# A change to a kernel

A Trainium2 kernel in raw Bass. Each change is traced through the code before it is run; then its result is given, and at the end why.

## The inputs

From the reference program:

~~~python
kernel_name = 'mk_cond_resid_d1_seqx_r2_8d1098'
_drawn_inputs = setup_inputs
def setup_inputs(seed: int=0):
    np.random.seed(seed)
    _w = jnp.asarray
    def _rec_inputs():
        import jax
        import jax.numpy as jnp
        _rk = jax.random.key(seed)
        x = -0.0003929 + 0.9999 * jax.random.normal(jax.random.fold_in(_rk, 1), (64, 128, 2048), jnp.float32)
        _lenS = 128 - jax.random.randint(jax.random.fold_in(_rk, 7), (64,), 0, max(1, 128 // 4) + 1, jnp.int32)
        _lenS2 = 128 - jax.random.randint(jax.random.fold_in(_rk, 8), (64,), 0, max(1, 128 // 4) + 1, jnp.int32)
        itok_B_8_3872 = jax.random.randint(jax.random.fold_in(_rk, 11), (64,), 8, 3873, jnp.int32)
        return (x, itok_B_8_3872)
    x, itok_B_8_3872 = _rec_inputs()
    def _L0_cond_setup():
        import math
        import jax, jax.numpy as jnp
        import numpy as np
        H, N, B, L = (128, 64, 16, 2048)
        DT_MIN, DT_MAX = (0.001, 0.1)
        def _get_kernel(log_dt, C, log_A_real, A_imag, length):
            Cc = C[..., 0] + 1j * C[..., 1]
            dt = jnp.exp(log_dt)
            A = -jnp.exp(log_A_real) + 1j * A_imag
            dtA = A * dt[:, None]
            P = dtA[:, :, None] * jnp.arange(length, dtype=jnp.float32)
            Cs = Cc * (jnp.exp(dtA) - 1.0) / A
            K = 2.0 * jnp.einsum('hn,hnl->hl', Cs, jnp.exp(P)).real
            return K
        key = jax.random.key(seed)
        ks = jax.random.split(key, 6)
        u = jax.random.normal(ks[0], (B, H, L), dtype=jnp.float32)
        length = jax.random.randint(ks[1], (B,), 0, L)
        log_dt = jax.random.uniform(ks[2], (H,), dtype=jnp.float32) * (math.log(DT_MAX) - math.log(DT_MIN)) + math.log(DT_MIN)
        C = jax.random.normal(ks[3], (H, N, 2), dtype=jnp.float32)
        log_A_real = jnp.log(0.5 * jnp.ones((H, N), dtype=jnp.float32))
        A_imag = math.pi * jnp.broadcast_to(jnp.arange(N, dtype=jnp.float32), (H, N))
        D = jax.random.normal(ks[4], (H,), dtype=jnp.float32)
        return {'u': u, 'length': length, 'log_dt': log_dt, 'C': C, 'log_A_real': log_A_real, 'A_imag': A_imag, 'D': D}
    _L0_cond_all = _L0_cond_setup()
    _L0_cond_in = {k: v for k, v in _L0_cond_all.items() if k in ('log_dt', 'C', 'log_A_real', 'A_imag', 'D')}
    del _L0_cond_all
    return {'x': x, 'itok_B_8_3872': itok_B_8_3872, 'L0_cond_log_dt': _L0_cond_in['log_dt'], 'L0_cond_C': _L0_cond_in['C'], 'L0_cond_log_A_real': _L0_cond_in['log_A_real'], 'L0_cond_A_imag': _L0_cond_in['A_imag'], 'L0_cond_D': _L0_cond_in['D']}
def setup_inputs(seed=0):
    import zlib
    import numpy as np
    out = dict(_drawn_inputs(seed))
    spreads = {'L0_cond_log_A_real': (-0.6931471824645996, 0.2)}
    factors = {}
    for name, (base, spread) in spreads.items():
        noise = np.random.default_rng([zlib.crc32(name.encode()), seed]).standard_normal(out[name].shape)
        drawn = base * np.exp(spread * noise) if base else spread * noise
        out[name] = jnp.asarray(drawn.astype(out[name].dtype))
    for name, factor in factors.items():
        out[name] = (out[name] * factor).astype(out[name].dtype)
    return out
~~~

## The kernel

This version passes the check below. Parts that the changes do not touch are left out, as marked.

~~~python
import math
from contextlib import ExitStack
import concourse.bass as bass
from concourse import mybir
ALU = mybir.AluOpType
ACT = mybir.ActivationFunctionType
F32 = mybir.dt.float32
F32R = mybir.dt.float32r
I32 = mybir.dt.int32
B, H, L, N = 64, 128, 2048, 64
P = 128
BLK = 128
CHUNK = 2 * BLK
HALF = L // 2
CPH = HALF // CHUNK
NC = 2 * CPH
SQ = 16
SLOTS = 6
GROUPS = H // SLOTS
KROW = 384
PAD = BLK - 1
POWERS = [2 ** k for k in range(11)]
NPOW = len(POWERS)
# ... lines 24 to 29 stand in the diff
STEPS = [("R", 0), ("R", 1),
         ("B1", 12), ("B2", 12), ("X1", 12), ("X2", 12), ("Y1", 12), ("Y2", 12),
         ("B1", 8), ("B2", 8), ("X1", 8), ("X2", 8), ("Y1", 8), ("Y2", 8),
         ("Y1", 0), ("Y1", 4), ("Y2", 0), ("Y2", 4),
# ... lines 34 to 40 left out
WARM, WARM_K = 16, 6
ROUND = 1.5 * 2.0 ** 23
def s4d_kernel(nc, x, length, log_dt, C, log_A_real, A_imag, D, out):
    ctx = ExitStack()
    with ctx:
        def sb(name, shape, dt=F32):
            return ctx.enter_context(nc.sbuf_tensor(name, shape, dt))
        def sem(name):
            return ctx.enter_context(nc.semaphore(name))
        krows = nc.dram_tensor("krows", [H, KROW], F32)
# ... lines 51 to 53 left out
        dvec = sb("dvec", [P, SQ])
        pw = sb("pw", [P, NPOW])
# ... lines 56 to 59 left out
        wide = sb("wide", [P, 3 * NPOW * N])
        em1 = sb("em1", [P, N])
        small = sb("small", [P, 7, N])
        lre_flat = sb("lre", [P, NPOW * N])
        lim_flat = sb("lim", [P, NPOW * N])
        NXY = sb("NXY", [P, SQ, 2, 3, N])
        mag_flat = sb("mag", [P, NPOW * N])
        NR = sb("NR", [P, 2, 3, 2, N])
        sgn = sb("sgn", [P, 2])
        ksb = sb("ksb", [P, SQ, P])
        ident = sb("ident", [P, P])
        W1 = sb("W1", [P, 2, H, SQ])
        W2 = sb("W2", [P, 2, SQ, H])
        B1 = sb("B1", [P, H, SQ])
        B2 = sb("B2", [P, H, SQ])
        q1 = sb("q1", [P, NPOW * N])
        q2 = sb("q2", [P, NPOW * N])
# ... lines 77 to 83 stand in the diff
        xs = [xall[:, i, :] for i in range(SLOTS)]
        room = sb("room", [P, 8, NC * B])
        uhi = [sb(f"uhi{i}", [P, NC * B], F32R) for i in range(3)]
        ulo = [sb(f"ulo{i}", [P, NC * B], F32R) for i in range(3)]
        uod = [sb("uod0", [P, NC * B]), room[:, 4], sb("uod2", [P, NC * B])]
        turned = [room[:, 2 + i, 0:EVERY].rearrange("p (j b) -> p j b", b=B) for i in range(2)]
        mid = [sb(f"mid{i}", [P, 3, B]) for i in range(2)]
        zhi = [sb(f"zhi{i}", [P, NC * B], F32R) for i in range(2)]
        zlo = [sb(f"zlo{i}", [P, NC * B], F32R) for i in range(2)]
# ... lines 93 to 95 left out
        tw1, tw2 = (room[:, i].rearrange("p (a b c) -> p a b c", a=2, b=SQ) for i in (5, 6))
        pf = [sb("pf0", [P, 2, CHUNK]), room[:, 7].rearrange("p (a q) -> p a q", a=2)]
        fhi = [sb(f"fhi{i}", [P, CHUNK], F32R) for i in range(2)]
        flo = [sb(f"flo{i}", [P, CHUNK], F32R) for i in range(2)]
        traw = [sb(f"traw{i}", [P, CHUNK]) for i in range(2)]
        thi = [sb(f"thi{i}", [P, CHUNK], F32R) for i in range(2)]
        tlo = [sb(f"tlo{i}", [P, CHUNK], F32R) for i in range(2)]
        npn = NPOW * N
# ... lines 104 to 106 left out
        lre = view(lre_flat[:])
        NB = room[:].rearrange("p s t -> p (s t)").rearrange("p (i c n) -> p i c n", i=SQ, n=N)
        mag = view(mag_flat[:])
        sn, sh = (view(ksb[:].rearrange("p g t -> p (g t)"), q * npn) for q in range(2))
        cs = view(wide, npn)
        bsel = NXY[:].rearrange("p i t c n -> p (i t c n)")[:, 0:H * SQ].rearrange("p (h i) -> p h i", i=SQ)
        nb_temps = [xall[:, 4 + q // 2, q % 2 * (HALF // 2):(q % 2 + 1) * (HALF // 2)] for q in range(4)]
        ang, lim = view(wide), view(lim_flat[:])
# ... lines 115 to 117 left out
        xt = [bank("xt_even"), bank("xt_odd")]
        vb = [bank(f"v{i}") for i in range(2)]
        yb = [[bank(f"y{i}{k}") for k in range(2)] for i in range(2)]
        pro = [vb[0], vb[1], yb[0][0], yb[0][1], yb[1][0]]
        k_banks = [vb[1], yb[0][0], yb[1][0], yb[0][0], yb[1][0]]
        b0 = yb[1][1][:, CHUNK:CHUNK + 2 * SQ].rearrange("p (w b) -> p w b", w=2)
        turns = yb[1][1][:, 0:2 * 4 * N].rearrange("p (c k n) -> p c k n", c=2, n=N)
        l1r, norm, g_re, g_im, t1, t2, t3 = (small[:, i, :] for i in range(7))
# ... lines 126 to 137 left out
        s_lam = sem("s_lam")
        s_ex0 = sem("s_ex0")
        s_norm = sem("s_norm")
# ... lines 141 to 159 left out
        s_xini = sem("s_xini")
# ... lines 161 to 171 left out
        s_x = [sem(f"s_x{i}") for i in range(SLOTS)]
        s_out = [sem(f"s_out{i}") for i in range(SLOTS)]
# ... lines 174 to 189 left out
        s_y = sem("s_y")
        s_uhi = sem("s_uhi")
        s_ulo = sem("s_ulo")
        s_uod = sem("s_uod")
        s_zhi = sem("s_zhi")
        s_zlo = sem("s_zlo")
# ... lines 196 to 202 left out
        s_pred = sem("s_pred")
        s_pf = sem("s_pf")
        x_v = x.rearrange("b h (m f t) -> h f b m t", f=2, t=CHUNK)
        o_v = out.rearrange("b h (m f t) -> h f b m t", f=2, t=CHUNK)
# ... lines 207 to 220 left out
        def chan(g, j):
            return g * SLOTS + j
        def chunks(t):
            return t[:, 0:NC * B].rearrange("p (c b) -> p c b", b=B)
        def exists(g, j, d):
            return not isinstance(g, int) or 0 <= chan(g, j) + d < H
        def level(eng, link, table, turn, temps, k):
            m = 2 ** k
            old, new = slice(SQ - m, SQ), slice(SQ - 2 * m, SQ - m)
# ... lines 230 to 237 left out
            eng.tensor_tensor(rc, re, c, ALU.mult)
            eng.tensor_tensor(is_, im, s, ALU.mult)
            eng.tensor_tensor(rs, re, s, ALU.mult)
            link(eng.tensor_tensor(ic, im, c, ALU.mult))
            eng.tensor_tensor(re_new, rc, is_, ALU.subtract)
            return eng.tensor_tensor(im_new, rs, ic, ALU.add)
        def filled(eng, t):
            eng.wait_ge(s_fill[t % BANKS], t // BANKS + 1)
        def four(t):
            name, i = STEPS[t]
            if name == "R":
                return pro[t % BANKS][:, 0:3 * H].rearrange("p (k h) -> p k h", h=H)
            if name in ROWS:
                return pro[t % BANKS][:].rearrange("p (h i) -> p h i", i=4)
            return pro[t % BANKS][:].rearrange("p (i h) -> p i h", h=H)
# ... lines 253 to 257 left out
                return {"B1": B1[:], "B2": B2[:], "X1": W1[:, 0], "Y1": W1[:, 1]}[name][:, :, i:i + 4]
            return W2[:, 1 if name == "Y2" else 0, i:i + 4, :]
        def sign(t):
            return {("R", 1): sgn[:, 1:2]}.get(STEPS[t], sgn[:, 0:1] if STEPS[t][0] in SIGNED else None)
# ... lines 262 to 267 stand in the diff
        block = ctx.enter_context(nc.Block())
        @block.sync
        def _(sp):
            sp.dma_start(prm[:, 0:1], log_dt.rearrange("(h a) -> h a", a=1)).then_inc(s_prm, 16)
            sp.dma_start(prm[:, 1:1 + N], log_A_real).then_inc(s_prm, 16)
            sp.dma_start(cin[:], C.rearrange("h n c -> h (n c)")).then_inc(s_ca, 16)
            sp.dma_start(aim[:], A_imag).then_inc(s_ca, 16)
            for f in range(2):
                sp.dma_start(ilen[f * B:(f + 1) * B, :], length.rearrange("(b a) -> b a", a=1)).then_inc(s_len, 16)
            def load_x(g, j):
# ... lines 278 to 287 stand in the diff
                sp.dma_start(traw[j % 2][:], src).then_inc(s_t[j % 2], 16)
            def store_k(c, g, done):
                dst = bass.AP(krows.ap().tensor, (8 * g[0] + c) * KROW, [[SQ, SQ], [8 * KROW, len(g)], [1, SQ]])
                sp.dma_start(dst, ksb[c * SQ:(c + 1) * SQ, g[0]:g[-1] + 1, c * SQ:(c + 1) * SQ]).then_inc(done, 16)
            for j in range(4):
                load_x(0, j)
            sp.wait_ge(s_pool0, 1)
            sp.dma_start(dvec[SQ - 1:P:SQ, :], D.rearrange("(g c) -> c g", c=8),
                         allow_slow_non_contiguous=True).then_inc(s_d, 16)
            sp.dma_start(krows.ap()[:, CHUNK:CHUNK + PAD], zpad[:]).then_inc(s_kz, 16)
            sp.wait_ge(s_nb, 3)
            for j in range(4, SLOTS):
                load_x(0, j)
            sp.wait_ge(s_kfin, 1)
            for c in range(2):
                store_k(c, range(0, 1), s_kd_first)
            sp.wait_ge(s_kz, 16)
            sp.wait_ge(s_kd_first, 16 * 2)
            for j in range(2):
                load_t(0, j)
            tables_placed(sp)
            sp.dma_start(bsel[0:N], B1[0:N]).then_inc(s_bsel, 16)
            sp.dma_start(bsel[N:P], B2[N:P]).then_inc(s_bsel, 16)
            for c in range(2, 8):
                store_k(c, range(0, 1), s_kd_eight)
            sp.wait_ge(s_kd_eight, 16 * 6)
            def slot(g, j):
                h = chan(g, j)
                start = isinstance(g, int) and g == 0
                early = isinstance(g, int) and g < 2
                if exists(g, j, 3) and not (start and j + 3 < SLOTS):
                    if exists(g, j, -3):
                        sp.wait_ge(s_out[(j + 3) % SLOTS], 32 * on(g, j, 3)[0])
                    load_x(*on(g, j, 3))
                if early and 2 <= h <= 5:
                    sp.wait_ge(s_kfin, 2)
                    for c in range(2 * h - 4, 2 * h - 2):
                        store_k(c, range(1, 5), s_kd_next)
                if early and h == 6:
                    sp.wait_ge(s_kd_next, 16 * 8)
                if early and 6 <= h <= 9:
                    sp.wait_ge(s_kfin, 3)
                    for c in range(2 * h - 12, 2 * h - 10):
                        store_k(c, range(5, SQ), s_kd_rest)
                if early and h == 10:
                    sp.wait_ge(s_kd_rest, 16 * 8)
                if exists(g, j, 2):
                    sp.wait_ge(s_intra, h + 1)
                    load_t(*on(g, j, 2))
                if exists(g, j, -1):
# ... lines 338 to 349 stand in the diff
            def link(ins):
                done[0] += 1
                ins.then_inc(s_gp, 1)
                pool.wait_ge(s_gp, done[0])
# ... lines 354 to 357 left out
            link(pool.iota(mask[0:B, :], pattern=[[2 * CHUNK, CPH], [1, CHUNK]], base=0, channel_multiplier=0))
            link(pool.iota(mask[B:P, :], pattern=[[2 * CHUNK, CPH], [1, CHUNK]], base=CHUNK, channel_multiplier=0))
# ... lines 360 to 364 left out
            for k in range(NPOW):
# ... lines 366 to 369 left out
            pool.wait_ge(s_ex0, 1)
            pool.wait_ge(s_ca, 16 * 2)
            c_re = cin[:].rearrange("p (n c) -> p c n", c=2)[:, 0, :]
# ... lines 373 to 380 stand in the diff
            link(pool.tensor_tensor(t3, c_im, ar, ALU.mult))
            link(pool.tensor_tensor(g_im, c_re, ai, ALU.mult))
            link(pool.tensor_tensor(g_im, g_im, t3, ALU.add))
# ... lines 384 to 386 left out
            pool.tensor_scalar(dvec[:], dvec[:], 1.0, None, ALU.add).then_inc(s_d, 1)
            pool.wait_ge(s_norm, 2)
            pool.tensor_tensor(g_re, g_re, norm, ALU.mult).then_inc(s_g, 1)
            pool.tensor_tensor(g_im, g_im, norm, ALU.mult).then_inc(s_g, 1)
            pool.memset(NB[:, SQ - 1, 1, :], 1.0)
            link(pool.memset(NB[:, SQ - 1, 2, :], 0.0))
            pool.wait_ge(s_lam, 1)
            fine = [(lre[:, k], lim[:, k]) for k in range(4)]
# ... lines 395 to 400 left out
            late = slice(0, SQ // 2)
# ... lines 402 to 404 left out
            pool.tensor_copy(NXY[:, late, 0, 2, :], NXY[:, late, 0, 0, :]).then_inc(s_xdup, 1)
            for n in range(2):
                part = mask[:, n * 512:(n + 1) * 512]
                pool.tensor_scalar(part, part, flen[:, 0:1], None, ALU.is_lt).then_inc(s_mask, 1)
            tables_placed(pool)
            def f_low(g, j):
                pool.wait_ge(s_fhi, chan(g, j) + 1)
                if exists(g, j, -2):
                    pool.wait_ge(s_y, 2 * chan(g, j) - 2)
                pool.tensor_tensor(flo[j % 2][:], pf[j % 2][:, 1, ::-1], fhi[j % 2][:].bitcast(F32),
                                   ALU.subtract).then_inc(s_flo, 1)
            def t_low(g, j):
                pool.wait_ge(s_thi, chan(g, j) + 1)
                pool.tensor_tensor(tlo[j % 2][:], traw[j % 2][:, ::-1], thi[j % 2][:].bitcast(F32),
                                   ALU.subtract).then_inc(s_tlo, 1)
            def channel(g, j):
# ... lines 421 to 429 left out
                if exists(g, j, -2):
                    f_low(*on(g, j, -2))
                    if not exists(g, j, -3):
# ... lines 433 to 438 left out
                if exists(g, j, -2) and exists(g, j, -3):
                    t_low(*on(g, j, -2))
            groups(pool, lambda g, j: channel(g, j) if exists(g, j, -1) else None)
            for h in (H - 2, H - 1):
                f_low(h // SLOTS, h % SLOTS)
                t_low(h // SLOTS, h % SLOTS)
        @block.scalar
        def _(act):
            def copy(dst, src):
                return act.activation(dst, src, ACT.Copy)
            def x_high(g, j):
                act.wait_ge(s_tr, 2 * chan(g, j) + 1)
                copy(uhi[j % 3][:], xt[0][:]).then_inc(s_uhi, 1)
            def x_odd(g, j):
                act.wait_ge(s_tr, 2 * chan(g, j) + 2)
                copy(uod[j % 3][:], xt[1][:]).then_inc(s_uod, 1)
# ... lines 455 to 464 left out
            act.wait_ge(s_angles, 1)
            flat = ang.rearrange("p k n -> p (k n)")
            act.activation(q1[:], flat, ACT.Identity, bias=rnd[:, 0:1],
# ... lines 468 to 475 stand in the diff
            act.activation(sn_flat, flat, ACT.Sin).then_inc(s_sin, 1)
            act.wait_ge(s_sin, 1)
            act.activation(sh_flat, sh_flat, ACT.Square, scale=math.sqrt(2.0)).then_inc(s_sin, 1)
            act.wait_ge(s_sin, 3)
# ... lines 480 to 489 stand in the diff
            def take(first, last):
                for t in range(STEPS.index(first), STEPS.index(last) + 1):
                    if t not in BY_VECTOR:
                        filled(act, t)
                        if sign(t) is None:
                            copy(place(t), four(t)).then_inc(s_free[t % BANKS], 1)
                        else:
                            act.activation(place(t), four(t), ACT.Copy, scale=sign(t)).then_inc(s_free[t % BANKS], 1)
            def double_b(i):
                copy(NB[:, i, 0::3, :], NB[:, i, 1:3, :]).then_inc(s_bdup, 1)
            def double_xy(i, table):
                copy(NXY[:, i, table, 2, :], NXY[:, i, table, 0, :]).then_inc(s_xydup, 1)
            take(("R", 0), ("R", 1))
            both = slice(0, 2)
            act.wait_ge(s_nb, 1)
            double_b(slice(12, 16))
            act.wait_ge(s_nxy, 1)
            double_xy(slice(12, 16), both)
# ... lines 508 to 510 left out
            double_b(slice(8, 12))
            take(("X2", 12), ("Y2", 12))
            act.wait_ge(s_nxy, 2)
            double_xy(slice(8, 12), both)
            take(("B1", 8), ("Y1", 8))
            act.wait_ge(s_nxy, 3)
            double_xy(slice(0, SQ // 2), 1)
# ... lines 518 to 521 left out
            copy(b0[:, 0], B1[:, 0, :])
            copy(b0[:, 1], B2[:, 0, :]).then_inc(s_b0, 1)
# ... lines 524 to 527 left out
            copy(k_all, k_bank).then_inc(s_kz0, 1)
            act.wait_ge(s_kz0, 1)
            at_zero = [t.rearrange("p g (c i) -> p g c i", i=SQ)[:, 0, :, SQ - 1] for t in (k_all, k_bank)]
            act.activation(at_zero[0], at_zero[1], ACT.Identity, bias=dvec[:, 0:1]).then_inc(s_kfin, 1)
            def k_copy(k):
                act.wait_ge(s_kfill, k + 1)
                copy(*k_part(k)).then_inc(s_ksb, 1)
            def e_high(g, j):
                act.wait_ge(s_et, chan(g, j) + 1)
                copy(ehi[j % 2][:], e_bank(j)[:, 0:P]).then_inc(s_ehi, 1)
            def e_odd(g, j):
                copy(eod[j % 2][:], e_bank(j)[:, P:2 * P]).then_inc(s_eod, 1)
            def f_high(g, j):
                if exists(g, j, -1):
                    act.wait_ge(s_pf, chan(g, j))
                else:
                    act.wait_ge(s_pf0, 2)
                if exists(g, j, -2):
                    act.wait_ge(s_y, 2 * chan(g, j) - 2)
                copy(fhi[j % 2][:], pf[j % 2][:, 1, ::-1]).then_inc(s_fhi, 1)
            def t_high(g, j):
                act.wait_ge(s_t[j % 2], 16 * (chan(g, 0) // 2 + j // 2 + 1))
                copy(thi[j % 2][:], traw[j % 2][:, ::-1]).then_inc(s_thi, 1)
            def turned_halves(dst, src):
                copy(dst[0:N], src[N:P])
                return copy(dst[N:P], src[0:N])
            def turn_odds(g, j):
                act.wait_ge(s_in, chan(g, j) + 1)
                turned_halves(turned[j % 2][:, 0:3], chunks(vb[j % 2])[:, 1:6:2]).then_inc(s_turn1, 1)
            def turn_pairs(g, j):
                act.wait_ge(s_pairs, chan(g, j) + 1)
                turned_halves(turned[j % 2][:, 3:5], chunks(vb[j % 2])[:, 2:5:2]).then_inc(s_turn2, 1)
            def turn_evens(g, j):
                act.wait_ge(s_evens, chan(g, j) + 1)
                turned_halves(turned[j % 2][:, 0:3], chunks(vb[j % 2])[:, 2:7:2]).then_inc(s_turn4, 1)
            def z_high(g, j):
                act.wait_ge(s_states, chan(g, j) + 1)
                copy(zhi[j % 2][:, B:], vb[j % 2][:, B:NC * B]).then_inc(s_zhi, 1)
            def slot(g, j):
# ... lines 567 to 578 stand in the diff
                        k_copy(j)
                    t_high(*one)
                if has0:
                    z_high(*here)
                if has2 and has0:
                    x_high(*two)
                    e_high(*two)
                    e_odd(*two)
                if has1:
                    turn_pairs(*one)
# ... lines 589 to 594 stand in the diff
            x_odd(0, 1)
            turn_odds(0, 0)
            e_high(0, 1)
            e_odd(0, 1)
            f_high(0, 0)
            turn_pairs(0, 0)
# ... lines 601 to 606 stand in the diff
            def link(ins):
                done[0] += 1
                ins.then_inc(s_dve, 1)
                dve.wait_ge(s_dve, done[0])
            def less(dst, src, high):
                return dve.tensor_tensor(dst, src, high.bitcast(F32), ALU.subtract)
            def x_low(g, j):
                dve.wait_ge(s_uhi, chan(g, j) + 1)
                return less(ulo[j % 3][:], xt[0][:], uhi[j % 3][:]).then_inc(s_ulo, 1)
# ... lines 616 to 618 left out
            def reduced(step, k, r, src):
                if step == 0:
                    return dve.tensor_scalar(r, src, -87.0, 87.0, ALU.max, ALU.min)
                if step == 1:
                    return dve.tensor_scalar(k, r, LOG2E, ROUND, ALU.mult, ALU.add)
                if step == 2:
                    return dve.tensor_scalar(k, k, ROUND, None, ALU.subtract)
                part = LN2A if step == 3 else LN2B
                return dve.scalar_tensor_tensor(out=r, in0=k, scalar=-part, in1=r, op0=ALU.mult, op1=ALU.add)
            def series(q, k, r, two_k):
                dve.tensor_scalar(two_k.bitcast(I32), k, 127.0, float(2 ** 23), ALU.add, ALU.mult)
                link(dve.tensor_scalar(q, r, 1.0 / math.factorial(7), None, ALU.mult))
                for d in range(6, 0, -1):
                    link(dve.scalar_tensor_tensor(out=q, in0=q, scalar=1.0 / math.factorial(d), in1=r,
                                                  op0=ALU.add, op1=ALU.mult))
            def times_two_k(dst, q, two_k):
                return dve.scalar_tensor_tensor(out=dst, in0=q, scalar=1.0, in1=two_k, op0=ALU.add, op1=ALU.mult)
# ... lines 636 to 647 left out
            k, r, q, src = whole[:, 0:n], q2[:, 0:n], q3[:, 0:n], arg[:, 0:NEXP, :].rearrange("p k n -> p (k n)")
            dve.wait_ge(s_arg, NEXP)
            reduced(0, k, r, src).then_inc(s_round, 1)
            dve.wait_ge(s_pool0, 1)
# ... lines 652 to 657 stand in the diff
            link(reduced(4, k, r, src))
            dve.tensor_scalar(k.bitcast(I32), k, 127.0, float(2 ** 23), ALU.add, ALU.mult)
            link(dve.tensor_scalar(q, r, 1.0 / math.factorial(7), None, ALU.mult))
            for d in (6, 5):
                link(dve.scalar_tensor_tensor(out=q, in0=q, scalar=1.0 / math.factorial(d), in1=r,
                                              op0=ALU.add, op1=ALU.mult))
# ... lines 664 to 666 left out
            for part in (c1, 2 * math.pi - c1):
                link(dve.scalar_tensor_tensor(out=flat, in0=q1[:], scalar=-part, in1=flat, op0=ALU.mult, op1=ALU.add))
            dve.tensor_scalar(flat, flat, 3.1415925, -3.1415925, ALU.min, ALU.max).then_inc(s_ang, 1)
            for d in range(4, 0, -1):
                link(dve.scalar_tensor_tensor(out=q, in0=q, scalar=1.0 / math.factorial(d), in1=r,
                                              op0=ALU.add, op1=ALU.mult))
            link(times_two_k(mag[:, 0:NPOW:STRIDE, :], q.rearrange("p (k n) -> p k n", n=N),
                             k.rearrange("p (k n) -> p k n", n=N)))
            dve.tensor_tensor(em1[:], q[:, 0:N], k[:, 0:N], ALU.mult)
            for d in range(1, STRIDE):
                new = mag[:, d:NPOW:STRIDE, :]
# ... lines 678 to 703 stand in the diff
                return NXY[:, i, :, c, :]
            def y_table(i, c):
                return NXY[:, i, 1, c, :]
# ... lines 707 to 715 stand in the diff
            dve.wait_ge(s_nxy, 2)
            level(dve, link, y_table, coarse[3], temps, 3).then_inc(s_nxy, 1)
            dve.wait_ge(s_nxy, 3)
            level(dve, link, x_table, coarse[3], temps, 3).then_inc(s_nxy, 1)
            for k in range(2):
                dve.memset(zhi[k][:, 0:B].bitcast(F32), 0.0)
                dve.memset(zlo[k][:, 0:B].bitcast(F32), 0.0)
# ... lines 723 to 728 left out
            def add_d(g):
                k0 = ksb[:, g, :].rearrange("p g (c i) -> p g c i", i=SQ)[:, :, :, SQ - 1]
                d0 = dvec[:, g].unsqueeze(2).broadcast_to([P, g.stop - g.start, 8])
                dve.wait_ge(s_d, 17)
                dve.tensor_tensor(k0, k0, d0, ALU.add).then_inc(s_kfin, 1)
            square = [P, SQ, SQ]
            def first_table(n):
                w1, w2 = (w.unsqueeze(2).broadcast_to(square) for w in (W1[:, n, 0, :], W2[:, n, :, 0]))
                b1, b2 = (b0[:, w].unsqueeze(1).broadcast_to(square) for w in range(2))
                prod1, prod2 = (t[:, n * CHUNK:(n + 1) * CHUNK] for t in (yb[0][0], q2))
                dve.tensor_tensor(prod1.rearrange("p (b c) -> p b c", b=SQ), w1, b1, ALU.mult)
                link(dve.tensor_tensor(prod2.rearrange("p (b c) -> p b c", b=SQ), w2, b2, ALU.mult))
                dve.tensor_tensor(pf[0][:, n], prod1, prod2, ALU.subtract).then_inc(s_pf0, 1)
            def e_low(g, j):
                dve.wait_ge(s_eod, chan(g, j) + 1)
                less(elo[j % 2][:], e_bank(j)[:, 0:P], ehi[j % 2][:]).then_inc(s_elo, 1)
            def choose(g, j, part):
# ... lines 746 to 751 stand in the diff
            def pairs(g, j):
                h, z, m, w = chan(g, j), chunks(vb[j % 2]), mid[j % 2], turned[j % 2]
                dve.wait_ge(s_turn1, h + 1)
                times(m[:], w[:, 0:3], h, 1, z[:, 2:7:2]).then_inc(s_mid1, 1)
                dve.wait_ge(s_mid1, h + 1)
                times(z[:, 2:7:2], z[:, 1:6:2], h, 0, m[:]).then_inc(s_pairs, 1)
            def fours(g, j):
                h, z, m, w = chan(g, j), chunks(vb[j % 2]), mid[j % 2], turned[j % 2]
# ... lines 760 to 767 left out
            def odds(g, j):
                h, z, m, w = chan(g, j), chunks(vb[j % 2]), mid[j % 2], turned[j % 2]
                dve.wait_ge(s_turn4, h + 1)
                times(m[:], w[:, 0:3], h, 1, z[:, 3:8:2]).then_inc(s_mid4, 1)
                dve.wait_ge(s_mid4, h + 1)
                times(z[:, 3:8:2], z[:, 2:7:2], h, 0, m[:]).then_inc(s_states, 1)
            def z_low(g, j):
                dve.wait_ge(s_zhi, chan(g, j) + 1)
                less(zlo[j % 2][:, B:], vb[j % 2][:, B:NC * B], zhi[j % 2][:, B:]).then_inc(s_zlo, 1)
            def slot(g, j):
# ... lines 778 to 789 stand in the diff
                if has0:
                    z_low(*here)
                if has2 and has0:
                    x_low(*two)
                    e_low(*two)
                if has1:
                    fours(*one)
                if isinstance(g, int) and g == 0 and j == 1:
                    dve.wait_ge(s_ksb, 1)
                    add_d(slice(1, 5))
                if isinstance(g, int) and g == 0 and j == 4:
                    dve.wait_ge(s_ksb, 4)
                    add_d(slice(5, SQ))
# ... lines 803 to 808 stand in the diff
            pairs(0, 0)
            e_low(0, 1)
# ... lines 811 to 819 stand in the diff
            def keep_warm(n, bank):
                for _ in range(n):
                    pe.transpose(bank[:, 0:P], ident[:], ident[:])
            def turn_x(g, j, par):
                pe.wait_ge(s_x[j], 32 * (g + 1))
                if exists(g, j, -1):
                    pe.wait_ge(s_uod if par else s_ulo, chan(g, j))
                for c in range(CPH):
                    b = 2 * c + par
                    mm = pe.transpose(xt[par][:, c * P:(c + 1) * P], xs[j][:, b * BLK:(b + 1) * BLK], ident[:])
                mm.then_inc(s_tr, 1)
            def turn_e(g, j):
                if exists(g, j, -1):
                    pe.wait_ge(s_pf, chan(g, j))
                else:
                    pe.wait_ge(s_pf0, 1)
                if exists(g, j, -3):
                    pe.wait_ge(s_pred, 2 * chan(g, j) - 4)
                pe.transpose(e_bank(j)[:, 0:P], pf[j % 2][:, 0, 0:P], ident[:])
                pe.transpose(e_bank(j)[:, P:2 * P], pf[j % 2][:, 0, P:2 * P], ident[:]).then_inc(s_et, 1)
            def three(o, a_hi, a_lo, b_hi, b_lo, start, stop):
                pe.matmul(o, a_hi, b_hi, start=start, stop=False, skip_group_check=True)
                pe.matmul(o, a_hi, b_lo, start=False, stop=False, skip_group_check=True)
                return pe.matmul(o, a_lo, b_hi, start=False, stop=stop, skip_group_check=True)
            def chunk_sums(g, j):
                h, k = chan(g, j), j % 2
                cols = slice(0, EVERY)
                v = vb[k][:, B:NC * B]
                pe.wait_ge(s_uhi, h + 1)
                pe.wait_ge(s_elo, h + 1)
                pe.wait_ge(s_ulo, h + 1)
                if exists(g, j, -2):
                    pe.wait_ge(s_zlo, h - 1)
                three(v, ehi[k][:], elo[k][:], uhi[j % 3][:, cols], ulo[j % 3][:, cols], True, False)
                pe.wait_ge(s_eod, h + 1)
# ... lines 855 to 861 stand in the diff
                if c == 0:
                    pe.wait_ge(s_tlo, chan(g, j) + 1)
                    if not exists(g, j, -1):
# ... lines 865 to 871 stand in the diff
                               stop=False, skip_group_check=True)
                if c == CPH - 1:
                    mm.then_inc(s_intra, 1)
            def from_state(g, j, c):
                k, b = j % 2, slice(c * P, (c + 1) * P)
# ... lines 877 to 884 stand in the diff
                has0, has1, has2 = exists(g, j, 0), exists(g, j, 1), exists(g, j, 2)
                first = isinstance(g, int) and g == 0 and j == 0
                if has1 and not first:
                    chunk_sums(*one)
                if has2 and not first:
                    turn_x(*two, 0)
                    turn_x(*two, 1)
                if isinstance(g, int) and g == 0 and 1 <= j <= 4:
                    pe.wait_ge(s_pred, 2 * j - 1)
# ... lines 894 to 896 left out
                if has0:
                    for c in range(2):
                        toep_even(*here, c)
                        toep_odd(*here, c)
                if has2 and has0:
                    turn_e(*two)
                if has0:
                    for c in range(2, CPH):
                        toep_even(*here, c)
                        toep_odd(*here, c)
                    for c in range(CPH):
                        from_state(*here, c)
            def source(t, r):
# ... lines 910 to 916 left out
                return NXY[:, i + r, 0 if name[0] == "X" else 1, a:a + 2]
            def turn(first, last):
                for t in range(STEPS.index(first), STEPS.index(last) + 1):
                    if t >= BANKS:
                        pe.wait_ge(s_free[t % BANKS], t // BANKS)
                    for r in range(3 if STEPS[t][0] == "R" else 4):
# ... lines 923 to 925 left out
                        mm = pe.transpose(dst, source(t, r).rearrange("p c n -> p (c n)"), ident[:])
                    mm.then_inc(s_fill[t % BANKS], 1)
# ... lines 928 to 931 left out
            def k_fenced(k):
                re, im = slice(0, N), slice(N, P)
                for n, g in enumerate(K_GROUPS[k]):
                    mm = pe.matmul(k_banks[k][:, n * P:(n + 1) * P], yk(re, g), bk(B1, re, g), start=n == 0, stop=False,
                                   skip_group_check=True)
                mm.then_inc(s_khalf, 1)
                pe.wait_ge(s_khalf, k + 1)
                for n, g in enumerate(K_GROUPS[k]):
                    mm = pe.matmul(k_banks[k][:, n * P:(n + 1) * P], yk(im, g), bk(B2, im, g), start=False, stop=True,
                                   skip_group_check=True)
                mm.then_inc(s_kfill, 1)
            def k_rest(k):
                pe.wait_ge(s_bsel, 32)
                every = slice(0, P)
# ... lines 946 to 953 stand in the diff
            pe.wait_ge(s_bdup, 1)
            turn(("B1", 12), ("B2", 12))
            pe.wait_ge(s_xydup, 1)
# ... lines 957 to 967 left out
            pe.wait_ge(s_blate, 2)
            turn(("B2", 0), ("B2", 4))
            pe.wait_ge(s_nxy, 4)
# ... lines 971 to 982 stand in the diff
            turn_x(0, 2, 0)
            turn_x(0, 2, 1)
            chunk_sums(0, 1)
# ... lines 986 to 1002 left out
~~~

## The check

Each version is built for the chip and then run in the instruction-level simulator with its race detector on. The run must end, and the outputs must be finite and agree with the reference within bounds. A version can fail by a data race, a semaphore race, a deadlock, NaN or inf, wrong values, a read of memory that it has not written, or a refusal by the build. The simulator fills memory that was never written with NaN and refuses most reads of bytes that still belong to an earlier tile. The race detector takes semaphore waits and drains, with what follows from them, as order. Queue order serves between TensorE's matmuls and transposes, except in the row-tile case below; on another engine it does not order a compute instruction's write after an earlier compute instruction's read, whatever the distance. It also counts as data races, when nothing orders them, two engines on one PSUM bank and 32-partition quadrant, reads included; two matmuls from different row tiles of one tiling mode into one bank and quadrant; and two Pool instructions in which different Q7 cores both read or both write the same 16 partitions, the cores being counted from each operand's start partition. A wait on an engine's compute instruction covers its earlier compute instructions. Most reads of SBUF or PSUM bytes last written under another tensor's name are refused, padding included.

## Change 1, to the kernel above

~~~diff
--- before.py
+++ after.py
@@ -24,6 +24,7 @@
 R_POW = POWERS.index(CHUNK)
 A_POW = POWERS.index(SQ)
 EVERY = (NC - 1) * B
+LAST = [slice(0, 512), slice(512, 768), slice(768, HALF)]
 STRIDE = 4
 NEXP = len(POWERS[::STRIDE])
 BANKS = 5
@@ -77,7 +78,7 @@
         q3 = sb("q3", [P, NPOW * N])
         q4 = sb("q4", [P, NPOW * N])
         RV = sb("RV", [P, 8, H])
-        tick = sb("tick", [P, 2])
+        tick = sb("tick", [P, 5])
         zpad = sb("zpad", [P, PAD])
         mask = sb("mask", [P, HALF], I32)
         xall = sb("xall", [P, SLOTS, HALF])
@@ -262,6 +263,11 @@
         def tables_placed(eng):
             for t in range(T_K - BANKS, T_K):
                 eng.wait_ge(s_free[t % BANKS], t // BANKS + 1)
+        def store_last(eng, cols, f):
+            j = (H - 1) % SLOTS
+            m = slice(cols.start // CHUNK, cols.stop // CHUNK)
+            eng.dma_start(o_v[H - 1, f, :, m],
+                          xs[j][f * B:(f + 1) * B, :].rearrange("p (m t) -> p m t", t=CHUNK)[:, m]).then_inc(s_out[j], 16)
         def k_part(k):
             g = K_GROUPS[k]
             return ksb[:, g[0]:g[-1] + 1, :], k_banks[k][:, 0:len(g) * P].rearrange("p (g t) -> p g t", t=P)
@@ -278,10 +284,10 @@
                 for f in range(2):
                     sp.dma_start(xs[j][f * B:(f + 1) * B, :].rearrange("p (m t) -> p m t", t=CHUNK),
                                  x_v[chan(g, j), f]).then_inc(s_x[j], 16)
-            def store(g, j, m=slice(0, CPH)):
+            def store(g, j):
                 for f in range(2):
-                    sp.dma_start(o_v[chan(g, j), f, :, m],
-                                 xs[j][f * B:(f + 1) * B, :].rearrange("p (m t) -> p m t", t=CHUNK)[:, m]
+                    sp.dma_start(o_v[chan(g, j), f],
+                                 xs[j][f * B:(f + 1) * B, :].rearrange("p (m t) -> p m t", t=CHUNK)
                                  ).then_inc(s_out[j], 16)
             def load_t(g, j):
                 src = bass.AP(krows.ap().tensor, chan(g, j) * KROW, [[1, P], [1, CHUNK]])
@@ -338,12 +344,12 @@
                     sp.wait_ge(s_pred, 2 * h)
                     store(*on(g, j, -1))
             groups(sp, slot)
-            last = ((H - 1) // SLOTS, (H - 1) % SLOTS)
-            for part in range(2):
-                sp.wait_ge(s_pred, 2 * H - 1 + part)
-                store(*last, slice(part * CPH // 2, (part + 1) * CPH // 2))
+            for n, cols in enumerate(LAST):
+                sp.wait_ge(s_pred, 2 * H - 1 + n)
+                store_last(sp, cols, 0)
             for j in range(SLOTS):
-                sp.wait_ge(s_out[j], 32 * len(range(j, H, SLOTS)) + (32 if j == last[1] else 0))
+                more = 32 * (len(LAST) - 1) if j == (H - 1) % SLOTS else 0
+                sp.wait_ge(s_out[j], 32 * len(range(j, H, SLOTS)) + more)
         @block.gpsimd
         def _(pool):
             done = [0]
@@ -373,8 +379,7 @@
             c_im = cin[:].rearrange("p (n c) -> p c n", c=2)[:, 1, :]
             pool.tensor_tensor(t1, ar, ar, ALU.mult)
             link(pool.tensor_tensor(t2, ai, ai, ALU.mult))
-            link(pool.tensor_tensor(norm, t1, t2, ALU.add))
-            pool.tensor_scalar(norm, norm, 0.5, None, ALU.mult).then_inc(s_norm, 1)
+            pool.tensor_tensor(norm, t1, t2, ALU.add).then_inc(s_norm, 1)
             link(pool.tensor_tensor(t3, c_im, ai, ALU.mult))
             link(pool.tensor_tensor(g_re, c_re, ar, ALU.mult))
             link(pool.tensor_tensor(g_re, t3, g_re, ALU.subtract))
@@ -468,8 +473,6 @@
                            scale=1.0 / (2 * math.pi)).then_inc(s_whole, 1)
             act.wait_ge(s_whole, 1)
             act.activation(q1[:], q1[:], ACT.Identity, bias=rnd[:, 1:2]).then_inc(s_whole, 1)
-            x_high(0, 0)
-            x_odd(0, 0)
             act.wait_ge(s_ang, 1)
             sn_flat, sh_flat = (t.rearrange("p k n -> p (k n)") for t in (sn, sh))
             act.activation(sh_flat, flat, ACT.Sin, scale=0.5).then_inc(s_sin, 1)
@@ -480,10 +483,12 @@
             act.activation(cs.rearrange("p k n -> p (k n)"), sh_flat, ACT.Identity, bias=pw[:, 0:1],
                            scale=-1.0).then_inc(s_sin, 1)
             act.wait_ge(s_lam, 1)
+            copy(NXY[:, SQ - 1, 0, 0, :], lre[:, 0, :])
+            copy(NXY[:, SQ - 1, 0, 1, :], lim[:, 0, :]).then_inc(s_xini, 1)
+            act.wait_ge(s_lam, 2)
             copy(turns[:, 0], lre[:, A_POW:A_POW + 4, :])
             copy(turns[:, 1], lim[:, A_POW:A_POW + 4, :]).then_inc(s_turns, 1)
-            copy(NXY[:, SQ - 1, 0, 0, :], lre[:, 0, :])
-            copy(NXY[:, SQ - 1, 0, 1, :], lim[:, 0, :]).then_inc(s_xini, 1)
+            act.wait_ge(s_lam, 3)
             for c, part in enumerate((lre, lim)):
                 copy(NR[:, c], part[:, R_POW:, :].unsqueeze(2).broadcast_to([P, 3, 2, N])).then_inc(s_rot, 1)
             act.wait_ge(s_pool0, 1)
@@ -567,12 +572,11 @@
                 here, one, two = (g, j), on(g, j, 1), on(g, j, 2)
                 has0, has1, has2 = exists(g, j, 0), exists(g, j, 1), exists(g, j, 2)
                 first = isinstance(g, int) and g == 0 and j == 0
-                if first:
-                    turn_odds(*one)
                 if has0:
                     turn_evens(*here)
                 if has1 and not first:
                     f_high(*one)
+                if has1:
                     turn_odds(*one)
                 if has1:
                     if isinstance(g, int) and g == 0 and 1 <= j <= 4:
@@ -589,6 +593,8 @@
                 if has2 and has0:
                     x_odd(*two)
             tables_placed(act)
+            x_high(0, 0)
+            x_odd(0, 0)
             e_high(0, 0)
             e_odd(0, 0)
             x_high(0, 1)
@@ -601,6 +607,9 @@
             t_high(0, 0)
             f_high(0, 1)
             groups(act, slot)
+            for n, cols in enumerate(LAST):
+                act.wait_ge(s_pred, 2 * H - 1 + n)
+                store_last(act, cols, 1)
         @block.vector
         def _(dve):
             done = [0]
@@ -652,6 +661,8 @@
             dve.tensor_tensor(ang[:, 1:, :], ang[:, 0, :].unsqueeze(1).broadcast_to([P, NPOW - 1, N]),
                               pw[:, 1:].unsqueeze(2).broadcast_to([P, NPOW - 1, N]), ALU.mult).then_inc(s_angles, 1)
             flat = ang.rearrange("p k n -> p (k n)")
+            dve.wait_ge(s_norm, 1)
+            dve.reciprocal(norm, norm).then_inc(s_norm, 1)
             dve.wait_ge(s_rounded, 2)
             dve.wait_ge(s_round, 1)
             link(reduced(3, k, r, src))
@@ -678,26 +689,26 @@
                 old = mag[:, d - 1:NPOW - 1:STRIDE, :]
                 link(dve.tensor_tensor(new, old, old, ALU.mult))
             dve.scalar_tensor_tensor(out=em1[:], in0=k[:, 0:N], scalar=-1.0, in1=em1[:], op0=ALU.add, op1=ALU.add)
-            dve.wait_ge(s_norm, 1)
-            dve.reciprocal(norm, norm).then_inc(s_norm, 1)
-            x_low(0, 0)
             dve.wait_ge(s_sin, 3)
             link(dve.scalar_tensor_tensor(out=t1, in0=sh[:, 0, :], scalar=-1.0, in1=mag[:, 0, :], op0=ALU.mult, op1=ALU.mult))
-            dve.tensor_tensor(lim, mag, sn, ALU.mult)
+            dve.tensor_tensor(lim[:, 0:A_POW], mag[:, 0:A_POW], sn[:, 0:A_POW], ALU.mult)
             dve.tensor_tensor(l1r, em1[:], t1, ALU.add)
             dve.wait_ge(s_sin, 4)
-            dve.tensor_tensor(lre, mag, cs, ALU.mult).then_inc(s_lam, 1)
+            def powers(lo, hi, parts):
+                for to, by in parts:
+                    ins = dve.tensor_tensor(to[:, lo:hi], mag[:, lo:hi], by[:, lo:hi], ALU.mult)
+                ins.then_inc(s_lam, 1)
+            powers(0, A_POW, [(lre, cs)])
+            powers(A_POW, R_POW, [(lim, sn), (lre, cs)])
             dve.wait_ge(s_lam, 1)
             l1i = lim[:, 0, :]
             dve.wait_ge(s_g, 2)
-            dve.tensor_tensor(t1, l1i, g_im, ALU.mult)
-            dve.tensor_tensor(t3, l1i, g_re, ALU.mult)
-            dve.tensor_tensor(t2, l1r, g_re, ALU.mult)
-            link(dve.tensor_tensor(em1[:], l1r, g_im, ALU.mult))
+            for to, part, g in ((t1, l1i, g_im), (t3, l1i, g_re), (t2, l1r, g_re), (em1[:], l1r, g_im)):
+                ins = dve.scalar_tensor_tensor(out=to, in0=part, scalar=2.0, in1=g, op0=ALU.mult, op1=ALU.mult)
+            link(ins)
             dve.tensor_tensor(NXY[:, SQ - 1, 1, 0, :], t2, t1, ALU.add)
             dve.tensor_tensor(NXY[:, SQ - 1, 1, 1, :], t3, em1[:], ALU.subtract).then_inc(s_yini, 1)
             dve.wait_ge(s_turns, 1)
-            dve.wait_ge(s_uod, 1)
             temps = [xt[0], q2, xt[1], q4]
             coarse = [(turns[:, 0, k], turns[:, 1, k]) for k in range(4)]
             def both(i, c):
@@ -707,9 +718,9 @@
             def x_table(i, c):
                 return NXY[:, i, 0, c, :]
             dve.wait_ge(s_xini, 1)
-            dve.wait_ge(s_ulo, 1)
             dve.wait_ge(s_yini, 1)
             link(level(dve, link, both, coarse[0], temps, 0))
+            powers(R_POW, NPOW, [(lim, sn), (lre, cs)])
             level(dve, link, both, coarse[1], temps, 1).then_inc(s_nxy, 1)
             dve.wait_ge(s_nxy, 1)
             level(dve, link, both, coarse[2], temps, 2).then_inc(s_nxy, 1)
@@ -746,6 +757,11 @@
                 a = part * 512
                 dve.memset(tick[:, part:part + 1], 0.0)
                 dve.copy_predicated(xs[j][:, a:a + 512], mask[:, a:a + 512], yb[j % 2][part][:]).then_inc(s_pred, 1)
+            def choose_last(n, cols):
+                j = (H - 1) % SLOTS
+                src = (yb[j % 2][0][:], yb[j % 2][1][:, 0:CHUNK], vb[(j + 1) % 2][:, 0:CHUNK])[n]
+                dve.memset(tick[:, 2 + n:3 + n], 0.0)
+                dve.copy_predicated(xs[j][:, cols], mask[:, cols], src).then_inc(s_pred, 1)
             def times(out, src, h, k, other):
                 return dve.scalar_tensor_tensor(out=out, in0=src, scalar=RV[:, k:k + 1, h], in1=other,
                                                 op0=ALU.mult, op1=ALU.add)
@@ -778,12 +794,14 @@
                 h = chan(g, j)
                 here, one, two, back = (g, j), on(g, j, 1), on(g, j, 2), on(g, j, -1)
                 has0, has1, has2, hasb = exists(g, j, 0), exists(g, j, 1), exists(g, j, 2), exists(g, j, -1)
+                if not has1:
+                    odds(*here)
                 if hasb:
                     dve.wait_ge(s_y, 2 * h - 1)
                     choose(*back, 0)
                     dve.wait_ge(s_y, 2 * h)
                     choose(*back, 1)
-                if has0:
+                if has0 and has1:
                     odds(*here)
                 if has1:
                     pairs(*one)
@@ -803,6 +821,7 @@
             dve.wait_ge(s_b0, 1)
             tables_placed(dve)
             first_table(0)
+            x_low(0, 0)
             e_low(0, 0)
             first_table(1)
             x_low(0, 1)
@@ -811,9 +830,9 @@
             fours(0, 0)
             dve.wait_ge(s_mask, 2)
             groups(dve, slot)
-            for part in range(2):
-                dve.wait_ge(s_y, 2 * H - 1 + part)
-                choose((H - 1) // SLOTS, (H - 1) % SLOTS, part)
+            for n, cols in enumerate(LAST):
+                dve.wait_ge(s_y, 2 * H - 1 + n)
+                choose_last(n, cols)
         @block.tensor
         def _(pe):
             pe.wait_ge(s_pool0, 1)
@@ -855,7 +874,11 @@
                 pe.wait_ge(s_uod, h + 1)
                 pe.matmul(v, eod[k][:], uod[j % 3][:, cols], start=False, stop=True,
                           skip_group_check=True).then_inc(s_in, 1)
+            def last_piece(g, j, c):
+                return c == CPH - 1 and not exists(g, j, 1)
             def y_cols(g, j, c):
+                if last_piece(g, j, c):
+                    return vb[(j + 1) % 2][:, 0:CHUNK]
                 return yb[j % 2][c // 2][:, (c % 2) * CHUNK:(c % 2 + 1) * CHUNK]
             def toep_even(g, j, c):
                 k, b = j % 2, slice(c * P, (c + 1) * P)
@@ -865,7 +888,10 @@
                         pe.wait_ge(s_pf0, 2)
                     if exists(g, j, -2):
                         pe.wait_ge(s_pred, 2 * chan(g, j) - 2)
-                three(y_cols(g, j, c), uhi[j % 3][:, b], ulo[j % 3][:, b], thi[k][:], tlo[k][:], c % 2 == 0, False)
+                if last_piece(g, j, c):
+                    pe.wait_ge(s_zlo, H - 1)
+                three(y_cols(g, j, c), uhi[j % 3][:, b], ulo[j % 3][:, b], thi[k][:], tlo[k][:],
+                      c % 2 == 0 or last_piece(g, j, c), False)
             def toep_odd(g, j, c):
                 k, b = j % 2, slice(c * P, (c + 1) * P)
                 mm = pe.matmul(y_cols(g, j, c)[:, BLK:2 * BLK], uod[j % 3][:, b], traw[k][:, :BLK - 1:-1], start=False,
@@ -877,8 +903,9 @@
                 if c == 0:
                     pe.wait_ge(s_flo, chan(g, j) + 1)
                     pe.wait_ge(s_zlo, chan(g, j) + 1)
-                mm = three(y_cols(g, j, c), zhi[k][:, b], zlo[k][:, b], fhi[k][:], flo[k][:], False, c % 2 == 1)
-                if c % 2:
+                mm = three(y_cols(g, j, c), zhi[k][:, b], zlo[k][:, b], fhi[k][:], flo[k][:], False,
+                           c % 2 == 1 or not exists(g, j, 1))
+                if c % 2 or c == 2 and not exists(g, j, 1):
                     mm.then_inc(s_y, 1)
             def slot(g, j):
                 here, one, two = (g, j), on(g, j, 1), on(g, j, 2)
@@ -946,8 +973,6 @@
                 for n, g in enumerate(K_GROUPS[k]):
                     mm = pe.matmul(k_banks[k][:, n * P:(n + 1) * P], yk(every, g), bk(bsel, every, g), start=True, stop=True)
                 mm.then_inc(s_kfill, 1)
-            turn_x(0, 0, 0)
-            turn_x(0, 0, 1)
             pe.wait_ge(s_rot, 2)
             turn(("R", 0), ("R", 1))
             keep_warm(WARM, pro[BANKS - 1])
@@ -971,12 +996,13 @@
             turn(("X1", 0), ("X1", 4))
             pe.wait_ge(s_xdup, 1)
             turn(("X2", 0), ("X2", 4))
-            keep_warm(WARM_K, xt[1])
             for t in range(STEPS.index(("Y1", 0)), STEPS.index(("B2", 4)) + 1):
                 pe.wait_ge(s_free[t % BANKS], t // BANKS + 1)
             k_fenced(0)
+            turn_x(0, 0, 0)
+            turn_x(0, 0, 1)
+            turn_e(0, 0)
             turn_x(0, 1, 0)
-            turn_e(0, 0)
             turn_x(0, 1, 1)
             chunk_sums(0, 0)
             turn_e(0, 1)
~~~

### Trace

1. Hunks in order.
- `LAST`: three column ranges, 0:512, 512:768, 768:1024.
- `tick` grows from 2 to 5 columns.
- `store_last`: per-half store of the last channel, on `s_out[j]`.
- `store` loses its `m` argument.
- The sync tail stores half f=0 in three pieces, with a new final count.
- Pool: `norm` loses the 0.5 and carries `s_norm`.
- Scalar: `x_high(0,0)`/`x_odd(0,0)` leave the sine code. `s_xini` goes first, with waits `s_lam` 1, 2, 3.
- Scalar slot: the first `turn_odds` comes after `turn_evens`.
- Scalar: the channel-0 copies land after `tables_placed`; three stores of half f=1 follow `groups`.
- Vector: `reciprocal` earlier; `lim`/`lre` in pieces; factor 2.0; waits on `s_uod` and `s_ulo` gone.
- Vector: `choose_last`; `odds` early when there is no next channel; `x_low(0,0)` after `first_table(0)`.
- Tensor: `last_piece` into `vb[(j+1)%2]`, extra `s_y`; `turn_x(0,0,*)` moved; `keep_warm(WARM_K, xt[1])` gone.

2. Norm. The old chain gave 1/(0.5·|A|²) = 2/|A|². Now `norm` holds 1/|A|², and `scalar=2.0, ... op0=ALU.mult, op1=ALU.mult` restores the 2 in all four products. Counts: Pool raises `s_norm` to 1, Vector's reciprocal to 2, and Pool waits for 2. Does removing a Pool link expose t1 or t2? Both are ready through the earlier link, and Vector's first write of t1 follows its wait `s_norm` 1, whose increment is on the instruction that read t1. Closed.

3. Could the earlier wait on `s_norm` deadlock? Pool needs `s_ex0` and `s_ca` 32. The printed Vector lines between the new and the old place of that wait raise only `s_ang` and link counts, and nothing printed in Pool before `norm` waits for those. The increment of `s_ex0` is in lines left out. No cycle follows from the printed lines.

4. Powers. `A_POW` = 4 and `R_POW` = 8. Increment 1 follows lim 0:4, l1r and lre 0:4. Increment 2 follows 4:8 of both, increment 3 follows 8:11.
- Readers: xini takes index 0 after 1; Pool's `fine` takes 0..3 after 1; `turns` takes 4..7 after 2; `NR` takes 8..10 after 3. All match.
- Vector's wait for 1 covers l1r, so the later write of em1 and t1 after l1r read them is also ordered.

5. Does piece 3 find its sources alive? It reads mag (its own buffer), sn (ksb columns 0:704) and cs (wide 704:1408). The level before it uses temps xt[0], q2, xt[1], q4, none of them a source. ksb is next written by the K copies, which need the tables, hence `s_rot`, hence `s_lam` 3. Closed for the printed writers.

6. Cycle check around `s_lam` 3. Vector needs `s_g` 2, `s_turns` 1, `s_xini` 1 and its own `s_yini` before level 0. Scalar gives xini after 1 and turns after 2, both raised before those waits, and only then waits for 3. Pool gives `s_g` before its own `s_lam` wait. No cycle.

7. Scratch in xt. The removed waits kept Vector's temps off channel 0's data. Now `turn_x(0,0,0)` follows `k_fenced(0)`, behind `pe.wait_ge(s_nxy, 4)`. Increments of `s_nxy`: level 1, level 2, y_table 3, x_table 3, so 4 is the last level's final instruction. All reads and writes of xt by Vector come before it. The removed warm-up no longer writes xt[1] either.

8. Start of channels.
- PE: turn_x(0,0,0), `s_tr` 1; then 2; turn_e(0,0) after `s_pf0` 1; turn_x(0,1,0) after `s_ulo` 1; turn_x(0,1,1) after `s_uod` 1.
- Scalar: K copies, x_high at 1, x_odd at 2, e_high at `s_et` 1, x_high(0,1) at `s_tr` 3.
- Vector: first_table(0), x_low(0,0) after `s_uhi` 1, e_low(0,0), first_table(1).

Each wait is met by something already issued. xt[0] is read by Scalar, then by Vector after `s_uhi`, then written by PE after `s_ulo`: no two engines share the bank. e_low still stands between turn_e(0,0) and first_table(1), as before, so a use of b0's bank by `e_bank` keeps its order (`e_bank` is left out).

9. Scalar's first slot: turn_evens(0,0) needs `s_evens` 1 from `fours(0, 0)`, issued before `groups`. turn_odds(0,1) needs `s_in` 2 from `chunk_sums(0, 1)`, also before. Vector's slot runs odds(0), then pairs(1), the same order. They write turned[0] and turned[1]. Closed.

10. Last channel: h = 127, g = 21, j = 1. The last piece is c = 3, in `vb[0][:, 0:256]`. Who still uses vb[0]? Channel 126, whose last reader is `z_low`. `pe.wait_ge(s_zlo, H - 1)` waits for 127, the count after channel 126. z_high(126) precedes it through `s_zhi`. z_low(126) sits in Vector's slot 126, and what that needs from PE is issued before PE's slot 127, so PE cannot starve it.

11. Accumulation. The Trainium skill's PSUM page says `first_mm` clears the whole bank's bits on the quadrants written. For c = 3 start is True on vb[0] over 256 columns, and the odd and state matmuls add. c = 2 starts yb[1][1], which now has only that group. The extra stop flags change no sums, by the same page. Values are unaffected.

12. Counts. Through channel 126 `s_y` is 254. c = 1 makes 255, c = 2 makes 256, c = 3 makes 257. Vector waits for 255, 256, 257 and reads yb[1][0], yb[1][1][0:256], vb[0][0:256]: the right columns in order. While Vector reads one bank PE writes another, c = 2 in yb[1][1], then c = 3 in vb[0]. vb[1], read by z_low(127), is not touched by these matmuls. `s_pred` goes 254 to 255, 256, 257.

13. Early odds(127). It waits for `s_turn4` 128, from Scalar's turn_evens(127), after fours(127) in Vector's slot 126. Does Scalar reach it without choose(126)? f_high(127) wants `s_y` 252, channel 125; nothing printed on Scalar's way there wants `s_pred` of 126. Would `not has1` also fire past H? The choose code after `groups` shows that the slots end at 127. In loops with symbolic g, `exists` returns True.

14. Stores. Pieces give m 0:2, 2:3, 3:4, on disjoint columns, after `s_pred` 255..257. The DMA page lists DMAs from SP and ACT as HWDGE, so Scalar may issue them. `s_out[1]`: 21·32 + 6·16 = 768; the wait is 32·22 + 64 = 768. The only earlier waits, up to 672, precede the load of channel 127, which `s_pred` 255 depends on, so no other increment can meet them. `tick` columns 2..4 exist.

15. Weighing. No fault was found. The riskiest new access is the last piece's write into vb[0], closed by `s_zlo` 127; next is xt as scratch, closed by `pe.wait_ge(s_nxy, 4)`. What remains open is unseen lines: the source of `s_ex0` and other uses of wide. The forecast is a pass.

Verdict before the run: it passes the check (chance of passing: 86 in 100).

### Result

The version passed the check. It also gave the right result on a Trainium2 chip.

## Why change 1 passed

A near version failed with a data race:

~~~text
PsumBankConflict: PSUM bank conflict (core 0): DVE READ(y11) and the earlier PE WRITE(y11) both use PSUM bank 7, partitions 0-31, and nothing orders them: the earlier instruction is PE instruction #5511 and engine DVE is only synchronized with PE instructions through #5508.
Prior Instruction I-4769 :  PE Matmult out=[dt.float32@y11_set+256:[[512, 128], [1, 256]]] in=[dt.float32r@fhi1_set:[[256, 128], [1, 256]], dt.float32r@zlo1_set+384:[[512, 128], [1, 128]]] start_tensor_calc=False stop_tensor_calc=True tile_size=(128, 128) tile_position=(0, 0)  update:S[s_y]++1
[cut]
~~~

From that version to this one:

~~~diff
--- before.py
+++ after.py
@@ -760,8 +760,7 @@
             def choose_last(n, cols):
                 j = (H - 1) % SLOTS
-                a = cols.start - cols.start % 512
+                src = (yb[j % 2][0][:], yb[j % 2][1][:, 0:CHUNK], vb[(j + 1) % 2][:, 0:CHUNK])[n]
                 dve.memset(tick[:, 2 + n:3 + n], 0.0)
-                dve.copy_predicated(xs[j][:, cols], mask[:, cols],
-                                    yb[j % 2][cols.start // 512][:, cols.start - a:cols.stop - a]).then_inc(s_pred, 1)
+                dve.copy_predicated(xs[j][:, cols], mask[:, cols], src).then_inc(s_pred, 1)
             def times(out, src, h, k, other):
                 return dve.scalar_tensor_tensor(out=out, in0=src, scalar=RV[:, k:k + 1, h], in1=other,
@@ -876,5 +875,9 @@
                 pe.matmul(v, eod[k][:], uod[j % 3][:, cols], start=False, stop=True,
                           skip_group_check=True).then_inc(s_in, 1)
+            def last_piece(g, j, c):
+                return c == CPH - 1 and not exists(g, j, 1)
             def y_cols(g, j, c):
+                if last_piece(g, j, c):
+                    return vb[(j + 1) % 2][:, 0:CHUNK]
                 return yb[j % 2][c // 2][:, (c % 2) * CHUNK:(c % 2 + 1) * CHUNK]
             def toep_even(g, j, c):
@@ -886,5 +889,8 @@
                     if exists(g, j, -2):
                         pe.wait_ge(s_pred, 2 * chan(g, j) - 2)
-                three(y_cols(g, j, c), uhi[j % 3][:, b], ulo[j % 3][:, b], thi[k][:], tlo[k][:], c % 2 == 0, False)
+                if last_piece(g, j, c):
+                    pe.wait_ge(s_zlo, H - 1)
+                three(y_cols(g, j, c), uhi[j % 3][:, b], ulo[j % 3][:, b], thi[k][:], tlo[k][:],
+                      c % 2 == 0 or last_piece(g, j, c), False)
             def toep_odd(g, j, c):
                 k, b = j % 2, slice(c * P, (c + 1) * P)
@@ -898,5 +904,6 @@
                     pe.wait_ge(s_flo, chan(g, j) + 1)
                     pe.wait_ge(s_zlo, chan(g, j) + 1)
-                mm = three(y_cols(g, j, c), zhi[k][:, b], zlo[k][:, b], fhi[k][:], flo[k][:], False, c % 2 == 1)
+                mm = three(y_cols(g, j, c), zhi[k][:, b], zlo[k][:, b], fhi[k][:], flo[k][:], False,
+                           c % 2 == 1 or not exists(g, j, 1))
                 if c % 2 or c == 2 and not exists(g, j, 1):
                     mm.then_inc(s_y, 1)
~~~

The easiest break is the last channel's final store split. Vector now reads the second piece of `LAST` (c = 2) alone, after `s_y` 256, while TensorE is still working on c = 3.

With the old `y_cols`, c = 2 and c = 3 share `yb[1][1]`, which the message calls y11, bank 7. Its matmul writes 256 columns from offset 256, the c = 3 half, with `zlo1` from 384, and Vector's read of y11 is synchronized only through an earlier TensorE instruction. Disjoint columns do not help: the PSUM page and the check both count by bank and 32-partition quadrant.

`return vb[(j + 1) % 2][:, 0:CHUNK]` moves c = 3 to `vb[0]`, and `choose_last` reads it there. Three further lines go with the move:
- `pe.wait_ge(s_zlo, H - 1)` states that the write comes after `z_low` of channel 126 has read `vb[0]`; TensorE has already waited for that count, 127, in `from_state` of channel 126.
- `c % 2 == 0 or last_piece(g, j, c)` starts a fresh group there, so nothing stale is added.
- `(yb[j % 2][0][:], yb[j % 2][1][:, 0:CHUNK], vb[(j + 1) % 2][:, 0:CHUNK])[n]` pairs each wait with a finished bank.

In the kernel before the change, Vector waited for `s_y` after both halves of a bank.

The trace in hindsight. The forecast was right. Steps 10 to 12 decide it: `s_zlo` 127 covers channel 126, `s_y` runs 255, 256, 257, and each read finds its bank idle. Step 12's "While Vector reads one bank PE writes another" is what the near version broke.

Recounted: `s_out[1]` is 21·32 + 6·16 = 768, and the wait 22·32 + 64 = 768. `A_POW` = 4 and `R_POW` = 8 hold.

Steps 3, 5 and 8 rested partly on lines left out: the increment of `s_ex0`, other uses of `wide`, and `e_bank`. The simulator pass and the right result on a chip settle these doubts for this version.

To carry over. When a PSUM result is handed to another engine in smaller pieces than a bank, check that the matmuls still to come write a different bank or quadrant, or are ordered after that engine's read by a wait or drain, since disjoint columns are no protection; if a bank is borrowed, check a wait on its last reader and a fresh start flag.
